# A change to a kernel

A Trainium2 kernel in Tile for eight cores. Each change is traced through the code before it is run; then its result is given, and at the end why.

## The inputs

From the reference program:

~~~python
kernel_name = 'mk_conv_preact_d2_conv_nchw192_122339'
~~~

The reference program's inputs, by name, type and shape, before any split over the cores:

~~~text
x: bfloat16 [2, 192, 64, 64]
L0_conv_w_qkv: bfloat16 [576, 192]
L0_conv_b_qkv: bfloat16 [576]
L0_conv_w_dw: bfloat16 [576, 1, 3, 3]
L0_conv_b_dw: bfloat16 [576]
L0_conv_w_proj: bfloat16 [192, 192]
L0_conv_b_proj: bfloat16 [192]
L0_conv_temperature: bfloat16 [4, 1, 1]
L1_conv_ln_w: bfloat16 [192]
L1_conv_ln_b: bfloat16 [192]
L1_conv_Wq: bfloat16 [192, 192]
L1_conv_Wk: bfloat16 [192, 192]
L1_conv_Wv: bfloat16 [192, 192]
L1_conv_w1: bfloat16 [1]
L1_conv_w2: bfloat16 [1]
~~~

## The kernel

This version passes the check below. Parts that the changes do not touch are left out, as marked.

~~~python
import numpy as np
import ml_dtypes
import concourse.bass as bass
import concourse.tile as tile
from concourse import mybir
F32 = mybir.dt.float32
BF = mybir.dt.bfloat16
AF = mybir.ActivationFunctionType
ALU = mybir.AluOpType
PSUM = bass.MemoryType.PSUM
ET = mybir.EngineType
C = 192
HD = 48
N = 4096
HC = 96
QC = 1024
EPS = 1e-5
def input_shard_spec():
    return {
        "x": ("core_a", None, None, None),
        "L0_conv_temperature": (("core_b", "hbm"), None, None),
    }
# ... lines 23 to 43 left out
def kernel(tc, ins, outs):
    nc = tc.nc
    V, A, T, G, S = nc.vector, nc.scalar, nc.tensor, nc.gpsimd, nc.sync
# ... lines 47 to 56 left out
    with (
        tc.tile_pool(name="ld", bufs=1) as ld,
# ... lines 59 to 61 left out
    ):
        xs = ld.tile([HC, 2, N], BF, name="xs")
# ... lines 64 to 67 left out
        cb = ld.tile([128, 644], BF, name="cb")
        A.dma_start(out=cb[:], in_=cb_d[:])
# ... lines 70 to 72 left out
        DUP = cb[0:48, 194:322]
        wq_sb = ld.tile([HD, 3, C], BF, name="wq_sb")
        for t in range(3):
            A.dma_start(out=wq_sb[:, t, :], in_=inp["L0_conv_w_qkv"][bass.ds(hidx * HD + t * C, HD), :])
        G6 = ld.tile([HC, 4, 96], F32, name="G6")
        A.dma_start(out=G6[:].rearrange("p k c -> p (k c)"), in_=cf_d[:, 0:384])
        prm = ld.tile([HD, 27], BF, name="prm")
# ... lines 80 to 82 left out
        b24 = ld.tile([24, 128], BF, name="b24")
        G.memset(b24[:], 0.0)
        G.dma_start(out=b24[0:12, 0:48], in_=inp["L0_conv_b_qkv"].rearrange("(r p) -> r p", p=48))
        G.dma_start(out=b24[12:24, 0:48], in_=inp["L0_conv_b_dw"].rearrange("(r p) -> r p", p=48))
        tempb = ld.tile([128, 1], BF, name="tempb")
        A.dma_start(out=tempb[:], in_=inp["L0_conv_temperature"].rearrange("a b c -> (a b c)").partition_broadcast(128))
        wp_sb = ld.tile([HC, 2, C], BF, name="wp_sb")
        S.dma_start(out=wp_sb[:], in_=inp["L0_conv_w_proj"].rearrange("(a p) c -> p a c", a=2))
        bp_sb = ld.tile([HC, 2], BF, name="bp_sb")
        S.dma_start(out=bp_sb[:], in_=inp["L0_conv_b_proj"].rearrange("(a p) -> p a", a=2))
        bdv_sb = ld.tile([HD, 4], BF, name="bdv_sb")
        S.dma_start(out=bdv_sb[:], in_=inp["L0_conv_b_dw"][2 * C:3 * C].rearrange("(h p) -> p h", h=4))
        w1_sb = ld.tile([HC, 3, 2, C], BF, name="w1_sb")
        for i, nme in enumerate(("Wq", "Wk", "Wv")):
            S.dma_start(out=w1_sb[:, i], in_=inp["L1_conv_" + nme].rearrange("(a p) c -> p a c", a=2))
        lnb_row = ld.tile([HC, 2, C], BF, name="lnb_row")
        S.dma_start(out=lnb_row[:, 0, :], in_=inp["L1_conv_ln_w"].partition_broadcast(HC))
        S.dma_start(out=lnb_row[:, 1, :], in_=inp["L1_conv_ln_b"].partition_broadcast(HC))
        lnb_col = ld.tile([HC, 2], BF, name="lnb_col")
        S.dma_start(out=lnb_col[:], in_=inp["L1_conv_ln_b"].rearrange("(a p) -> p a", a=2))
        w12 = ld.tile([128, 2], BF, name="w12")
        S.dma_start(out=w12[:, 0:1], in_=inp["L1_conv_w1"].partition_broadcast(128))
        S.dma_start(out=w12[:, 1:2], in_=inp["L1_conv_w2"].partition_broadcast(128))
        bad = ld.tile([128, 1], F32, name="bad")
        flag = ld.tile([1, 1], mybir.dt.int32, name="flag")
        def run(slow):
            sbc = tc.tile_pool(name="sbs" if slow else "sb", bufs=1)
            sb = sbc.__enter__()
            psc = tc.tile_pool(name="ps", bufs=1, space=PSUM)
            ps = psc.__enter__()
            def mt(name):
                return ps.tile([128, 512], F32, tag="m", name=name, bufs=2)
            def at_(name):
                return ps.tile([128, 512], F32, tag="acc", name=name, bufs=2)
            def st(name):
                return ps.tile([128, 2, 512], F32, tag="S", name=name, bufs=2)
            def mm(out, lhsT, rhs, start=True, stop=True, **kw):
                T.matmul(out, lhsT, rhs, start=start, stop=stop, **kw)
            l0c = tc.tile_pool(name="l0", bufs=1)
            l0 = l0c.__enter__()
            l0rc = tc.tile_pool(name="l0r", bufs=2)
            l0r = l0rc.__enter__()
            qkp = l0.tile([128, 66, 66], BF, name="qkp")
            vC = l0.tile([112, 66, 64], BF, name="vC")
            vA = l0.tile([112, 66, 64], BF, name="vA")
            vsb = l0.tile([128, 32, 64], BF, name="vsb")
            qd = l0.tile([128, 4, 2, 512], BF, name="qd")
            kh = l0.tile([128, 4, 512], BF, name="kh")
            if slow:
                G.memset(bad[:], 0.0)
            warm = sb.tile([128, 512], BF, name="warm")
            V.memset(warm[:], 0.0)
            WTr = sb.tile([HC, 2, 256], BF, name="WTr")
            V.memset(WTr[:], 0.0)
            dgv = sb.tile([112, 6, HD], BF, name="dgv")
# ... lines 138 to 148 left out
            G.memset(vA[64:112, :, 63:64], 0.0)
            def warmup(k, name):
                p = st(name)
                for i in range(k):
                    mm(p[:, i % 2, :], warm[:, 0:128], warm[:])
            st0 = sb.tile([HC, 12, 6], F32, name="st0")
            sA = sb.tile([HC, 2, 2], F32, name="sA")
            junk = l0.tile([HC, 1024], BF, name="junk")
            D2 = cb[:, 418:420]
            cmask = sb.tile([128, 1], F32, name="cmask")
            G.tensor_copy(cmask[:], cb[:, 546:547])
            def bnA(q):
                V.bn_stats(st0[:, q, :], xs[:, 0, q * 512:(q + 1) * 512])
            def actA(q):
                sl = slice(q * 1024, (q + 1) * 1024)
                A.activation(junk[:], xs[:, 1, sl], AF.Identity, accum_out=sA[:, 0, q - 2:q - 1])
                A.activation(junk[:], xs[:, 1, sl], AF.Square, accum_out=sA[:, 1, q - 2:q - 1])
# ... lines 166 to 178 left out
            actA(2)
            A.copy(WTv[:, :, 0:3, 0:48], pwv[:, :, :, 0:48])
            A.copy(WTv[:, :, 3, 0:48], pwv[:, :, 2, 0:48])
            V.tensor_copy(b24[:, 64:112], b24[:, 0:48])
            pp = mt("pprm")
            mm(pp[:, 0:27], DUP, prm[:])
            mm(pp[:, 32:56], b24[:], I128[0:24, 0:24])
            prmd = sb.tile([128, 33], F32, name="prmd")
            V.tensor_copy(prmd[:, 0:27], pp[:, 0:27])
            V.tensor_copy(prmd[:, 27:33].unsqueeze(2), pp[:, 32:56].rearrange("p (t g) -> p t g", g=4)[:, :, bass.ds(hidx, 1)])
            warmup(12, "w1")
            bnA(4)
            bnA(5)
            dg = sb.tile([128, 9, 64], BF, name="dg")
            for (r, t) in ((0, 0), (64, 1)):
                G.tensor_tensor(dg[r:r + 64], E64[r:r + 64].unsqueeze(1).to_broadcast([64, 9, 64]),
                                prmd[r:r + 64, t * 9:t * 9 + 9].unsqueeze(2).to_broadcast([64, 9, 64]), ALU.mult)
            wv9 = prmd[:, 18:27].rearrange("p (a b) -> p a b", b=3)
            for (r, dy, nd, dx, o) in ((0, 0, 1, 1, 0), (64, 1, 1, 1, 0), (0, 2, 1, 1, 1), (0, 0, 3, 0, 2), (64, 0, 3, 2, 2)):
                G.tensor_tensor(dgv[r:r + 48, o:o + nd, :], E64[r:r + 48, 0:48].unsqueeze(1).to_broadcast([48, nd, 48]),
                                wv9[r:r + 48, dy:dy + nd, dx:dx + 1].to_broadcast([48, nd, 48]), ALU.mult)
            actA(3)
            absT = sb.tile([128, 1], F32, name="absT")
            tempf = sb.tile([128, 1], F32, name="tempf")
            V.tensor_copy(tempf[:], tempb[:])
            V.scalar_tensor_tensor(absT[:], tempf[:], -1.0, tempf[:], ALU.mult, ALU.max)
            biasq = sb.tile([128, 1], F32, name="biasq")
            biask = sb.tile([128, 1], F32, name="biask")
            G.tensor_tensor(biasq[:], prmd[:, 30:31], cmask[:], ALU.add)
            if slow:
                G.tensor_copy(biask[:], cmask[:])
            else:
                G.tensor_tensor(biask[:], absT[:], cmask[:], ALU.mult)
                G.tensor_scalar(bad[:], absT[:], 30.0, 1.0, ALU.is_gt, ALU.mult)
# ... lines 213 to 215 left out
            def group_fin(p, name):
                g = sb.tile([HC, 2, 2], F32, name=name + "_g")
                V.tensor_copy(g[:].rearrange("p a s -> p (a s)"), p[0:96, 0:4])
                var = sb.tile([HC, 2], F32, name=name + "_v")
                V.tensor_tensor(var[:], g[:, :, 0], g[:, :, 0], ALU.mult)
                V.tensor_tensor(var[:], g[:, :, 1], var[:], ALU.subtract)
                V.tensor_scalar(var[:], var[:], 0.0, EPS, ALU.max, ALU.add)
                A.activation(var[:], var[:], AF.Ln)
                r = sb.tile([HC, 2], F32, name=name + "_r")
                A.activation(r[:], var[:], AF.Exp, scale=-0.5)
                return g[:, :, 0], r
            mv = sb.tile([HC, 2, 2], F32, name="mv")
            mq = sb.tile([HC, 2], F32, name="mq")
# ... lines 229 to 237 left out
            m0, r0 = group_fin(pg, "g0")
            warmup(8, "w2")
            WTs = sb.tile([HC, 2, 256], BF, name="WTs")
            V.tensor_scalar(WTs[:, 0, :], WTr[:, 0, :], r0[:, 0:1], None, ALU.mult)
            A.activation(WTs[:, 1, :], WTr[:, 1, :], AF.Identity, scale=r0[:, 1:2])
            mhl = sb.tile([HC, 2, 2], BF, name="mhl")
# ... lines 244 to 248 left out
            biasqk = sb.tile([128, 1], F32, name="biasqk")
# ... lines 250 to 255 left out
            biasv = sb.tile([128, 1], F32, name="biasv")
            V.tensor_tensor(biasv[:], prmd[:, 29:30], pbv[:, 0:1], ALU.subtract)
            V.tensor_tensor(biasv[:], biasv[:], pbv[:, 1:2], ALU.subtract)
            def pre_qk(c, p=None, act=False):
                p = mt(f"pqk{c}")[:] if p is None else p
                for a in range(2):
                    mm(p, WTs[:, a, 0:128], xs[:, a, c * 512:(c + 1) * 512], start=(a == 0), stop=(a == 1))
                o, i_ = qkp[:, 1 + 8 * c:9 + 8 * c, 1:65], p.rearrange("p (r w) -> p r w", r=8)
                if act:
                    A.activation(o, i_, AF.Identity, bias=biasqk[:])
                else:
                    V.tensor_scalar(o, i_, biasqk[:], None, ALU.add)
            def pre_v(c, p=None):
                p = mt(f"pv{c}")[:] if p is None else p
                for a in range(2):
                    mm(p, WTs[:, a, 128:256], xs[:, a, c * 512:(c + 1) * 512], start=(a == 0), stop=(a == 1))
                r0_, r1_ = 1 + 8 * c, 9 + 8 * c
                if c < 3:
                    A.activation(vC[0:64, r0_:r1_, :], p[0:64, :].rearrange("p (r w) -> p r w", r=8), AF.Identity, bias=biasv[0:64])
                else:
                    V.tensor_scalar(vC[0:64, r0_:r1_, :], p[0:64, :].rearrange("p (r w) -> p r w", r=8), biasv[0:64], None, ALU.add)
                G.tensor_copy(vC[64:112, r0_ - 1:r1_ - 1, :], vC[0:48, r0_:r1_, :])
                G.tensor_copy(vA[0:64, r0_:r1_, 1:64], vC[0:64, r0_:r1_, 0:63])
                G.tensor_copy(vA[64:112, r0_:r1_, 0:63], vC[0:48, r0_:r1_, 1:64])
            dws = {}
            def dw_taps(i, ks, mk=mt):
                if 0 in ks:
                    dws[i] = (mk(f"dq{i}"), mk(f"dk{i}"))
                pq, pk = dws[i]
                for k in ks:
                    dy, dx = k // 3, k % 3
                    for c in range(2):
                        r = (2 * i + c) * 8 + dy
                        for (pp_, p0) in ((pq, 0), (pk, 64)):
                            mm(pp_[64 * c:64 * c + 64, :], dg[p0:p0 + 64, k, :], qkp[p0:p0 + 64, r:r + 8, dx:dx + 64],
                               start=(k == 0), stop=(k == 8))
            def dw_ev(i):
                pq, pk = dws.pop(i)
                qr = l0r.tile([128, 512], BF, name="qr")
                kr = l0r.tile([128, 512], BF, name="kr")
                if i == 0:
                    A.activation(kr[:], pk[:], AF.Identity, bias=biask[:])
                V.tensor_scalar(qr[:], pq[:], biasq[:], None, ALU.add)
                if i > 0:
                    V.tensor_scalar(kr[:], pk[:], biask[:], None, ALU.add)
                sq = l0r.tile([128, 2, 512], BF, name="sq")
                V.tensor_tensor(sq[:, 0, :], qr[:], qr[:], ALU.mult)
                if i == 0:
                    A.activation(sq[:, 1, :], kr[:], AF.Square)
                else:
                    V.tensor_tensor(sq[:, 1, :], kr[:], kr[:], ALU.mult)
                dws[i] = (qr, kr, sq)
            def dw_norm(i):
                qr, kr, sq = dws[i]
                pn = mt(f"pn{i}")
                for w in range(2):
                    for t in range(4):
                        o = w * 8 + t * 2
                        mm(pn[:, o:o + 2], sq[0:112, w, t * 128:(t + 1) * 128], M2)
                rn = l0r.tile([128, 16], F32, name="rn")
                V.tensor_scalar(rn[:], pn[:, 0:16], 1e-24, None, ALU.max)
                dws[i] = (qr, kr, rn)
            def dw_rn(i):
                qr, kr, rn = dws[i]
                A.activation(rn[:], rn[:], AF.Ln, scale=float(2 ** 24))
                A.activation(rn[:], rn[:], AF.Exp, scale=-0.5)
                V.tensor_scalar(rn[:, 0:8], rn[:, 0:8], float(2 ** 12), None, ALU.mult)
                V.tensor_scalar(rn[:, 8:16], rn[:, 8:16], float(2 ** 12), tempf[:], ALU.mult, ALU.mult)
                R = l0r.tile([128, 16, 64], BF, name="R")
                V.tensor_copy(R[:, 8:16], rn[:, 8:16].unsqueeze(2).to_broadcast([128, 8, 64]))
                V.memset(R[:, 8:16, 48:49], 1.0)
                G.tensor_copy(R[:, 0:8], rn[:, 0:8].unsqueeze(2).to_broadcast([128, 8, 64]))
                G.memset(R[:, 0:8, 48:49], 1.0)
                dws[i] = (qr, kr, R)
            def dw_scale(i, ws=(1, 0)):
                qr, kr, R = dws[i]
                for w in ws:
                    raw = (qr, kr)[w]
                    pbc = mt(f"pbc{i}_{w}")
                    for t in range(4):
                        o = w * 8 + t * 2
                        mm(pbc[:, t * 128:(t + 1) * 128], R[:, o:o + 2, :].rearrange("p a b -> p (a b)"), I128)
                    if w == 0:
                        V.tensor_tensor(qd[:, i, 0, :], raw[:], pbc[:], ALU.mult)
                        V.tensor_copy(qd[0:64, i, 1, :], qd[64:128, i, 0, :])
                        V.tensor_copy(qd[64:128, i, 1, :], qd[0:64, i, 0, :])
                    else:
                        V.tensor_tensor(kh[:, i, :], raw[:], pbc[:], ALU.mult)
            def dw_v(i, half):
                if half == 0:
                    dws["v", i] = mt(f"dv{i}")
                pv = dws["v", i]
                for t in range(4 * half, 4 * half + 4):
                    r = (8 * i + t) * 2
                    for k, (src, dr) in enumerate(((vC, 0), (vC, 2), (vA, 0), (vA, 1), (vA, 2))):
                        mm(pv[:, t * 48:(t + 1) * 48], src[:, r + dr:r + dr + 2, :], dgv[:, k, :], start=(k == 0), stop=(k == 4))
                if half == 1:
                    dws.pop(("v", i))
                    V.tensor_copy(vsb[:, 8 * i:8 * i + 8, 0:48], pv[:, 0:384].rearrange("p (t c) -> p t c", t=8))
            acc_of, s_of, e_of = {}, {}, {}
            def avlag(n):
                vi = SEQ[n][0]
                m = n - VFIRST[vi]
                if vi == 0:
                    return 2
                return {0: 4, 1: 4, 2: 4, 3: 3, 4: 3, 5: 3}.get(m, 2)
            def emitS(n):
                vi, g, i, t, par = SEQ[n]
                s = st(f"s{n}")
                s_of[n] = s
                for c in range(2):
                    for r in range(2):
                        mm(s[64 * c:64 * c + 64, r, :],
                           kh[64 * r:64 * r + 64, i, t * 128 + 64 * c:t * 128 + 64 * c + 64],
                           qd[64 * r:64 * r + 64, g, par, :])
            def emitE(n):
                s = s_of.pop(n)
                e = l0r.tile([128, 1024], BF, name="e", bufs=7)
                e_of[n] = e
                sf = s[:].rearrange("p a b -> p (a b)")
                A.activation(e[:], sf, AF.Exp)
            def emitAV(n):
                vi, g, i, t, par = SEQ[n]
                first, last = n == VFIRST[vi], n == VLAST[vi]
                if first:
                    acc_of[vi] = (at_(f"acc{vi}a"), at_(f"acc{vi}b"))
                acc = acc_of[vi]
                e = e_of.pop(n)
                for b in range(2):
                    kt = 8 * i + 4 * b + t
                    col = 64 * (b ^ par)
                    for r in range(2):
                        mm(acc[r][col:col + 64, :], vsb[64 * r:64 * r + 64, kt, :], e[64 * r:64 * r + 64, b * 512:(b + 1) * 512],
                           start=first, stop=last)
            WpT = sb.tile([128, 4, C], BF, name="WpT")
            G.memset(WpT[:], 0.0)
            bpp = sb.tile([HC, 2], F32, name="bpp")
            Xcm = sb.tile([97, 2, N], BF, name="Xcm")
            S.dma_start(out=Xcm[96:97, 0, :], in_=one_d[:])
            xsq = sb.tile([HC, 2, N], BF, name="xsq")
            Xtm = sb.tile([128, 32, 194], BF, name="Xtm")
            G.memset(Xtm[:, :, 96:97], 1.0)
            G.memset(Xtm[:, :, 193:194], 1.0)
            gram = sb.tile([HC, 2, 97], F32, name="gram")
            def prep_proj(a):
                for hh in range(2):
                    p = mt(f"wpt{a}{hh}")
                    for h2 in range(2):
                        h = hh * 2 + h2
                        for r in (0, 64):
                            mm(p[r:r + 48, h2 * 96:h2 * 96 + 96], wp_sb[:, a, h * 48:(h + 1) * 48], I128[0:96, 0:96])
                    for r in (0, 64):
                        V.tensor_copy(WpT[r:r + 48, 2 * hh:2 * hh + 2, a * HC:(a + 1) * HC], p[r:r + 48, 0:192].rearrange("p (h c) -> p h c", h=2))
            def prep_projb():
                p = mt("pbp")
                for a in range(2):
                    for h in range(4):
                        mm(p[0:96, a:a + 1], WpT[0:48, h, a * HC:(a + 1) * HC], bdv_sb[:, h:h + 1], start=(h == 0), stop=(h == 3))
                V.tensor_tensor(bpp[:], p[0:96, 0:2], bp_sb[:], ALU.add)
            fin = {}
            s2g = [l0.tile([128, 512], F32, name=f"s2_{g}") for g in range(4)]
            s2b = [l0.tile([128, 512], BF, name=f"s2b_{g}") for g in range(4)]
            seen = set()
            def fin_acc(vi):
                g = VIS[vi][0]
                acc = acc_of.pop(vi)
                dst = s2b[g] if vi == LASTV[g] else s2g[g]
                if g in seen:
                    V.tensor_tensor(s2g[g][:], s2g[g][:], acc[0][:], ALU.add)
                    V.tensor_tensor(dst[:], s2g[g][:], acc[1][:], ALU.add)
                elif vi == 8:
                    for hh in range(2):
                        sl = slice(256 * hh, 256 * hh + 256)
                        A.copy(s2g[g][:, sl], acc[0][:, sl])
                        V.tensor_tensor(dst[:, sl], s2g[g][:, sl], acc[1][:, sl], ALU.add)
                else:
                    V.tensor_copy(s2g[g][:], acc[0][:])
                    V.tensor_tensor(dst[:], s2g[g][:], acc[1][:], ALU.add)
                seen.add(g)
            def fin_den(g):
                pd = mt(f"pd{g}")
                for t in range(4):
                    mm(pd[:, 2 * t:2 * t + 2], s2b[g][:, t * 128:(t + 1) * 128], D2)
                Rd = l0r.tile([128, 8], BF, name="rd")
                V.reciprocal(Rd[:], pd[:, 0:8])
                fin[g] = Rd
            def fin_send(g):
                s2, Rd = s2b[g], fin[g]
                pr_ = mt(f"prd{g}")
                for t in range(4):
                    for c in range(2):
                        mm(pr_[64 * c:64 * c + 64, t * 128:(t + 1) * 128], Rd[:, 2 * t + c:2 * t + c + 1].to_broadcast([128, 64]), I128)
                at = l0r.tile([128, 512], BF, name="at")
                V.tensor_tensor(at[:], s2[:], pr_[:], ALU.mult)
                ag = l0r.tile([128, 8, 512], BF, name="ag")
# ... lines 451 to 455 left out
            def fin_my(g):
                ag = fin[g]
                my = l0r.tile([128, 4, 512], BF, name="my")
                if g < 3:
                    G.tensor_copy(my[:], ag[:, bass.ds(bidx * 4, 4), :])
                else:
                    V.tensor_copy(my[:, 0:1], ag[:, bass.ds(bidx * 4, 1), :])
                    A.copy(my[:, 3:4], ag[:, bass.ds(bidx * 4 + 3, 1), :])
                    V.tensor_copy(my[:, 1:3], ag[:, bass.ds(bidx * 4 + 1, 2), :])
                fin[g] = my
            stL = sb.tile([HC, 2, 6], F32, name="stL")
            sL = sb.tile([HC, 2, 2], F32, name="sL")
            def fin_proj(g, a, hs=(0, 1, 2, 3)):
                my = fin[g]
                if 0 in hs:
                    mk = at_ if g == 3 and a == 1 else mt
                    fin[g, a] = [mk(f"pp{g}{a}{c}")[:] for c in range(2)]
                p = fin[g, a]
# ... lines 474 to 480 left out
                for c in range(2):
                    ch = 2 * g + c
                    sl = slice(ch * 512, (ch + 1) * 512)
                    if g == 3 and c == 1:
                        mm(p[c][0:96, :], I128[0:96, 0:96], xs[:, a, sl], start=False, stop=True)
                        A.activation(Xcm[0:96, a, sl], p[c][0:96, :], AF.Identity, bias=bpp[:, a:a + 1], accum_out=sL[:, a, 0:1])
                        A.activation(xsq[:, a, sl], Xcm[0:96, a, sl], AF.Square, accum_out=sL[:, a, 1:2])
                    else:
                        V.scalar_tensor_tensor(Xcm[0:96, a, sl], p[c][0:96, :], bpp[:, a:a + 1], xs[:, a, sl], ALU.add, ALU.add)
                        G.tensor_tensor(xsq[:, a, sl], Xcm[0:96, a, sl], Xcm[0:96, a, sl], ALU.mult)
                        if g == 3:
                            V.bn_stats(stL[:, a, :], Xcm[0:96, a, sl])
            def fin_tr(g, k):
# ... lines 494 to 501 left out
                if g == 3:
                    A.copy(o, i_)
                else:
                    V.tensor_copy(o, i_)
            def fin_gram(g, half):
# ... lines 507 to 516 left out
                if g == 0:
                    V.tensor_copy(gram[:], pv_)
                else:
                    V.tensor_tensor(gram[:], gram[:], pv_, ALU.add)
            e1p = sb.tile([HC, 2, 2], F32, name="e1p")
            def gram_sums(src, dst):
                gtmp = sb.tile([HC, 2, 96], F32, name="gtmp" + ("p" if dst is e1p else "s"))
                V.tensor_tensor(gtmp[:], src[:, :, 0:96], I128[0:96, 0:96].unsqueeze(1).to_broadcast([96, 2, 96]), ALU.mult)
                V.tensor_copy(dst[:, :, 0:1], src[:, :, 96:97])
                V.reduce_sum(dst[:, :, 1], gtmp[:], axis=mybir.AxisListType.X)
            def stat_prev():
                gram_sums(gram[:], e1p)
            Wc = sb.tile([HC, 3, 2, C], BF, name="Wc")
            M1T = sb.tile([HC, 2, 2, 97], BF, name="M1T")
            M1Z = sb.tile([HC, 2, C], BF, name="M1Z")
            WvT = sb.tile([HC, 2, C], BF, name="WvT")
            qb = sb.tile([HC, 2, 2], F32, name="qb")
            qbb = sb.tile([HC, 2, 2], BF, name="qbb")
            czq = sb.tile([97, 2], F32, name="czq")
            czb = sb.tile([HC, 2], BF, name="czb")
            WvTh = sb.tile([97, 2, C], BF, name="WvTh")
            ab = sb.tile([128, 2], F32, name="ab")
            tmpw = sb.tile([HC, 2, C], F32, name="tmpw")
            e12 = sb.tile([128, 2], F32, name="e12")
            mx = sb.tile([128, 1], F32, name="mx")
            def prep_ab(k):
                if k == 0:
                    V.tensor_tensor(mx[:], w12[:, 0:1], w12[:, 1:2], ALU.max)
                    V.tensor_scalar(e12[:], w12[:], mx[:], None, ALU.subtract)
                elif k == 1:
                    A.activation(e12[:], e12[:], AF.Exp)
                else:
                    V.tensor_tensor(mx[:], e12[:, 0:1], e12[:, 1:2], ALU.add)
                    V.reciprocal(mx[:], mx[:])
                    V.tensor_scalar(ab[:], e12[:], mx[:], None, ALU.mult)
            sm = sb.tile([HC, 2], F32, name="sm")
            def prep_w(i):
                G.tensor_tensor(tmpw[:], w1_sb[:, i], lnb_row[:, 0:1, :].to_broadcast([HC, 2, C]), ALU.mult)
                V.reduce_sum(sm[:], tmpw[:], axis=mybir.AxisListType.X)
                V.tensor_scalar(sm[:], sm[:], 1.0 / C, None, ALU.mult)
                G.tensor_tensor(Wc[:, i], tmpw[:], sm[:].unsqueeze(2).to_broadcast([HC, 2, C]), ALU.subtract)
            def prep_q(i):
                G.tensor_tensor(tmpw[:], w1_sb[:, i], lnb_row[:, 1:2, :].to_broadcast([HC, 2, C]), ALU.mult)
                V.reduce_sum(qb[:, i, :], tmpw[:], axis=mybir.AxisListType.X)
                V.tensor_copy(qbb[:, i, :], qb[:, i, :])
            def prep_m(dst):
                l, r_ = (0, 1) if dst == "T" else (1, 0)
                p = mt("pm" + dst)
                for cc_ in range(2):
                    for d in range(2):
                        mm(p[0:96, cc_ * 192:(cc_ + 1) * 192], Wc[:, l, d, cc_ * HC:(cc_ + 1) * HC], Wc[:, r_, d, :], start=(d == 0), stop=(d == 1))
                if dst == "T":
                    V.tensor_copy(M1T[:].rearrange("p a b c -> p (a b) c")[:, :, 0:96], p[0:96, 0:384].rearrange("p (k c) -> p k c", k=4))
                else:
                    V.tensor_copy(M1Z[:].rearrange("p a c -> p (a c)"), p[0:96, 0:384])
            def prep_s():
# ... lines 573 to 577 left out
                    for d in range(2):
                        mm(p[0:96, 2 + cc_:3 + cc_], Wc[:, 1, d, cc_ * HC:(cc_ + 1) * HC], qbb[:, 0, d:d + 1], start=(d == 0), stop=(d == 1))
                V.tensor_copy(M1T[:, :, 1, 96], p[0:96, 0:2])
                V.tensor_copy(czq[0:96, :], p[0:96, 2:4])
                V.tensor_copy(czb[:], p[0:96, 2:4])
                p = mt("pkc")
                for d in range(2):
                    mm(p[96:97, 0:1], qbb[:, 0, d:d + 1], qbb[:, 1, d:d + 1], start=(d == 0), stop=(d == 1), tile_position=(0, 96))
                V.tensor_copy(czq[96:97, 1:2], p[96:97, 0:1])
            wvT = sb.tile([HC, 2, C], BF, name="wvT")
            def prep_v(k):
                if k < 2:
                    p = mt(f"pwvT{k}")
                    for cc_ in range(2):
                        for d in range(2):
                            w_ = Wc[:, 2, d, cc_ * HC:(cc_ + 1) * HC] if k == 0 else w1_sb[:, 2, d, cc_ * HC:(cc_ + 1) * HC]
                            mm(p[0:96, cc_ * 192 + d * 96:cc_ * 192 + (d + 1) * 96], w_, I128[0:96, 0:96])
                    V.tensor_copy((WvT, wvT)[k][:].rearrange("p a c -> p (a c)"), p[0:96, 0:384])
                    return
                p = mt("pvb")
                for cc_ in range(2):
                    mm(p[96:97, 0:192], lnb_col[:, cc_:cc_ + 1], wvT[:, cc_, :], start=(cc_ == 0), stop=(cc_ == 1), tile_position=(0, 96))
                V.tensor_copy(WvTh[96:97, 1, :], p[96:97, 0:192])
            def true_max0(g):
                mx = l0r.tile([128, 2, 512], BF, name="mx0")
                first = [True, True]
                for i in range(4):
                    for t in range(4):
                        for par in range(2):
                            s = st("smx")
                            for c in range(2):
                                for r in range(2):
                                    mm(s[64 * c:64 * c + 64, r, :], kh[64 * r:64 * r + 48, i, t * 128 + 64 * c:t * 128 + 64 * c + 64],
                                       qd[64 * r:64 * r + 48, g, par, :])
                            for r in range(2):
                                b = r ^ par
                                if first[b]:
                                    V.tensor_copy(mx[:, b, :], s[:, r, :])
                                else:
                                    V.tensor_tensor(mx[:, b, :], mx[:, b, :], s[:, r, :], ALU.max)
                                first[b] = False
                mc = l0r.tile([128, 8], BF, name="mc0")
                for b in range(2):
                    p = mt("pmx")
                    for t in range(4):
                        mm(p[:, t * 128:(t + 1) * 128], mx[:, b, t * 128:(t + 1) * 128], I128)
                    V.reduce_max(mc[:, 4 * b:4 * b + 4], p[:].rearrange("p (t k) -> p t k", t=4), axis=mybir.AxisListType.X)
                p = mt("pmr")
                mm(p[0:8, 0:128], mc[:], I128)
                mr = l0r.tile([8, 128], BF, name="mr0")
                V.tensor_copy(mr[:], p[0:8, 0:128])
                for r in range(2):
                    for par in range(2):
                        b = r ^ par
                        S.dma_start(out=qd[48 + 64 * r:49 + 64 * r, g, par, :].rearrange("o (j t) -> o j t", j=4), in_=mr[4 * b:4 * b + 4, :])
            pre_qk(0)
            pre_qk(1, act=True)
            pre_qk(2, at_("pqa2")[:])
            pv01 = st("pv01")
            for c in range(2):
                pre_v(c, pv01[:, c, :])
            dw_taps(0, range(9))
            dw_ev(0)
            pv2 = st("pv2")
            pre_v(2, pv2[:, 0, :])
            pre_qk(3, pv2[:, 1, :], act=True)
            pre_qk(4, at_("pqa4")[:], act=True)
            warmup(3, "w3")
            dw_norm(0)
            dw_rn(0)
            dw_v(0, 0)
            dw_v(0, 1)
            warmup(4, "w4")
            dw_scale(0)
            VIS = [(0, (0, 1)), (1, (0, 1)), (0, (2,)), (1, (2,)), (0, (3,)), (2, (0, 1)), (1, (3,)), (2, (2, 3)), (3, (0, 1, 2, 3))]
            LASTV = {g: vi for vi, (g, _) in enumerate(VIS)}
            SEQ, VFIRST, VLAST = [], {}, {}
            for vi, (g, bl) in enumerate(VIS):
                VFIRST[vi] = len(SEQ)
                for i in bl:
                    for t in range(4):
                        for par in range(2):
                            SEQ.append((vi, g, i, t, par))
                VLAST[vi] = len(SEQ) - 1
            bg = {}
            def at_step(n, *fs):
                bg.setdefault(n, []).extend(fs)
            conv = {}
            def at_conv(n, *fs):
                conv.setdefault(n, []).extend(fs)
            for q in range(3):
                at_conv(q, lambda q=q: dw_taps(1, range(3 * q, 3 * q + 3)))
            at_conv(2, lambda: dw_ev(1))
            at_conv(4, lambda: dw_norm(1), lambda: pre_v(3))
            at_conv(5, lambda: dw_rn(1))
            at_conv(6, lambda: dw_scale(1, (1,)))
            at_conv(7, lambda: pre_v(4))
            at_conv(10, lambda: dw_scale(1, (0,)))
            at_conv(8, lambda: dw_v(1, 0))
            at_conv(9, lambda: dw_v(1, 1))
            for (b, i) in ((10, 2), (27, 3)):
                at_conv(b + 0, lambda i=i: pre_qk(2 * i + 1))
                at_conv(b + 1, lambda i=i: pre_v(2 * i + 1))
                if i < 3:
                    at_conv(b + 2, lambda i=i: pre_qk(2 * i + 2))
                    at_conv(b + 3, lambda i=i: pre_v(2 * i + 2))
                o = b + 4
                for q in range(5):
                    at_conv(o + q, lambda i=i, q=q: dw_taps(i, range(2 * q, min(9, 2 * q + 2))))
                at_conv(o + 4, lambda i=i: dw_ev(i))
                at_conv(o + 7, lambda i=i: dw_norm(i))
                at_conv(o + 8, lambda i=i: dw_v(i, 0))
                at_conv(o + 9, lambda i=i: dw_rn(i))
                at_conv(o + 10, lambda i=i: dw_v(i, 1))
                at_conv(o + 12, lambda i=i: dw_scale(i, (1,)))
                at_conv(o + 13, lambda i=i: dw_scale(i, (0,)))
            at_step(45, lambda: prep_proj(0))
            at_step(47, lambda: prep_proj(1))
            at_step(51, prep_projb)
            for vi in range(8):
                at_step(VLAST[vi] + 2, lambda vi=vi: fin_acc(vi))
            FS = {0: (60, 62, 69, (72, 73, 74, 75), (77, 78, 83, 84), (87, 88)),
                  1: (84, 86, 92, (94, 95, 96, 97), (99, 100, 104, 105), (107, 108)),
                  2: (101, 103, 109, (111, 112, 113, 114), (116, 117, 118, 119), (121, 122))}
            for g in range(3):
                sd, ss, sm_, sp, sx, sg = FS[g]
                at_step(sd, lambda g=g: fin_den(g))
                at_step(ss, lambda g=g: fin_send(g))
                at_step(sm_, lambda g=g: fin_my(g))
                for a in range(2):
                    for hh in range(2):
                        at_step(sp[2 * a + hh], lambda g=g, a=a, hh=hh: fin_proj(g, a, (2 * hh, 2 * hh + 1)))
                for k in range(4):
                    at_step(sx[k], lambda g=g, k=k: fin_tr(g, k))
                for k in range(2):
                    at_step(sg[k], lambda g=g, k=k: fin_gram(g, k))
            at_step(125, lambda: stat_prev())
            for k in range(3):
                at_step(56 + 5 * k, lambda k=k: prep_ab(k))
            for k, f in ((44, lambda: prep_w(0)), (46, lambda: prep_w(1)), (49, lambda: prep_w(2)), (53, lambda: prep_q(0)), (55, lambda: prep_q(1)),
                         (53, lambda: prep_m("T")), (54, lambda: prep_m("Z")), (63, lambda: prep_v(0)), (64, lambda: prep_v(1)), (65, lambda: prep_s()), (68, lambda: prep_v(2))):
                at_step(k, f)
            if slow:
                for n in sorted(conv):
                    for f in conv[n]:
                        f()
                conv = {}
                for g in range(4):
                    true_max0(g)
            for n in conv:
                bg[n] = conv[n] + bg.get(n, [])
            NS = 128
            emitS(0)
            emitS(1)
            avq = []
            for n in range(NS):
                emitE(n)
                while avq and n >= avq[0] + avlag(avq[0]):
                    emitAV(avq.pop(0))
                avq.append(n)
                for f in bg.pop(n, ()):
                    f()
                if n + 2 < NS:
                    emitS(n + 2)
            assert not bg, bg
            while avq:
                emitAV(avq.pop(0))
            fin_acc(8)
            warmup(6, "wa")
            fin_den(3)
            fin_send(3)
            warmup(16, "wb")
            fin_my(3)
            fin_proj(3, 0)
            fin_proj(3, 1)
            mvL = sb.tile([HC, 2, 2], F32, name="mvL")
            mqL = sb.tile([HC, 2], F32, name="mqL")
            for a in range(2):
                V.bn_aggr(mvL[:, a, :], stL[:, a, :])
            V.tensor_tensor(mqL[:], mvL[:, :, 0], mvL[:, :, 0], ALU.mult)
            V.tensor_tensor(mvL[:, :, 1], mqL[:], mvL[:, :, 1], ALU.add)
            pgL = mt("pgL")
            mm(pgL[0:96, 0:4], G6[:, 2, :], e1p[:].rearrange("p a s -> p (a s)"), start=True, stop=False)
            mm(pgL[0:96, 0:4], G6[:, 3, :], mvL[:].rearrange("p a s -> p (a s)"), start=False, stop=False)
            mm(pgL[0:96, 0:4], G6[:, 2, :], sL[:].rearrange("p a s -> p (a s)"), start=False, stop=True)
            m1, r1 = group_fin(pgL, "g1")
            for k in range(4):
                fin_tr(3, k)
            l0rc.__exit__(None, None, None)
            l0c.__exit__(None, None, None)
            psc.__exit__(None, None, None)
            l1c = tc.tile_pool(name="l1", bufs=1, reuse_waits="tile")
            l1 = l1c.__enter__()
            l1rc = tc.tile_pool(name="l1r", bufs=2, reuse_waits="tile")
            l1r = l1rc.__enter__()
            psc = tc.tile_pool(name="ps1", bufs=1, space=PSUM, reuse_waits="tile")
            ps1 = psc.__enter__()
            def tt_(name):
                return ps1.tile([128, 512], F32, tag="t", name=name, bufs=4)
            def ut_(name):
                return ps1.tile([128, 512], F32, tag="u", name=name, bufs=4)
            rm = sb.tile([HC, 2], F32, name="rm")
            V.tensor_tensor(rm[:], r1[:], m1, ALU.mult)
            Xg = l1.tile([HC, 2, QC], BF, name="Xg")
            def make_xg(n):
                for a in range(2):
                    V.tensor_scalar(Xg[:, a, n * 512:(n + 1) * 512], Xcm[0:96, a, bass.ds(hidx * QC + n * 512, 512)],
                                    r1[:, a:a + 1], rm[:, a:a + 1], ALU.mult, ALU.subtract)
            wst = sb.tile([HC, 2, 2], BF, name="wst")
            wsq = sb.tile([HC, 2, 2], BF, name="wsq")
            r2 = sb.tile([HC, 3, 2], F32, name="r2")
            cst = sb.tile([HC, 2, 2], F32, name="cst")
            rmh = sb.tile([HC, 2, 2], BF, name="rmh")
            onesf = sb.tile([HC, 128], F32, name="onesf")
# ... lines 792 to 806 left out
            cbc = sb.tile([128, 2], F32, name="cbc")
            A.copy(cbc[:], pc[:, 0:2])
            def tok_mm(p, k, sl):
                for a in range(2):
                    mm(p[:, 2 * k:2 * k + 2], Xcm[0:96, a, sl], wst[:, a, :], start=(a == 0), stop=False)
                for a in range(2):
                    mm(p[:, 2 * k:2 * k + 2], xsq[:, a, sl], wsq[:, a, :], start=False, stop=(a == 1))
            def tok_var(p, k, name):
                mu = sb.tile([128, k], F32, name=name + "_mu")
                e2 = sb.tile([128, k], F32, name=name + "_e2")
                pv_ = p[:, 0:2 * k].rearrange("p (j s) -> p j s", s=2)
                V.tensor_scalar(mu[:], pv_[:, :, 0], cbc[:, 0:1], None, ALU.add)
                V.tensor_scalar(e2[:], pv_[:, :, 1], cbc[:, 1:2], None, ALU.add)
                V.tensor_tensor(mu[:], mu[:], mu[:], ALU.mult)
                V.tensor_tensor(e2[:], e2[:], mu[:], ALU.subtract)
                V.tensor_scalar(e2[:], e2[:], 0.0, EPS, ALU.max, ALU.add)
                A.activation(e2[:], e2[:], AF.Ln)
                return e2
            Qa = l1.tile([97, 2, QC], BF, name="Qa")
            zst = {}
            def own_stats(n):
                p = tt_(f"pown{n}")
                for t in range(4):
                    tok_mm(p, t, bass.ds(hidx * QC + n * 512 + t * 128, 128))
                lnq = tok_var(p, 4, f"own{n}")
                Rq = l1r.tile([128, 4], BF, name="Rq")
                A.activation(Rq[:], lnq[:], AF.Exp, scale=-0.5)
                zst[n] = Rq
            def zmm(n, jc):
                p = ut_(f"pq{n}{jc}") if n == 0 else tt_(f"pq{n}{jc}")
                for a in range(2):
                    mm(p[0:97, :], M1T[:, a, jc, :], Xg[:, a, n * 512:(n + 1) * 512], start=(a == 0), stop=(a == 1))
                return p
            def rbc_of(n):
                Rq = zst.pop(n)
                p = tt_(f"pbq{n}")
                for t in range(4):
                    mm(p[0:97, t * 128:(t + 1) * 128], Rq[:, t:t + 1].to_broadcast([128, 97]), I128)
                rbc = l1r.tile([97, 512], F32, name="rbc")
                A.copy(rbc[:], p[0:97, :])
                return rbc
            def qa_fin(n, jc, p, rbc):
                qt_ = l1r.tile([97, 512], F32, name="qt_")
                V.tensor_tensor(qt_[:], p[0:97, :], rbc[:], ALU.mult)
                if jc == 1:
                    A.activation(Qa[:, jc, n * 512:(n + 1) * 512], qt_[:], AF.Identity, scale=rcol[:, jc:jc + 1], bias=czr[:, jc:jc + 1])
                else:
                    V.tensor_scalar(Qa[:, jc, n * 512:(n + 1) * 512], qt_[:], rcol[:, jc:jc + 1], czr[:, jc:jc + 1], ALU.mult, ALU.add)
            rstd = sb.tile([128, 32], F32, name="rstd")
            rstd15 = sb.tile([128, 32], F32, name="rstd15")
            nlr = sb.tile([128, 32], F32, name="nlr")
            stdb = sb.tile([128, 32], BF, name="stdb")
            def key_mm(j0, j1):
                p = tt_(f"ptk{j0}")
                for j in range(j0, j1):
                    tok_mm(p, j - j0, slice(j * 128, (j + 1) * 128))
                return p
            def key_stats(p, j0, j1):
                lv = tok_var(p, j1 - j0, f"key{j0}")
                A.activation(stdb[:, j0:j1], lv[:], AF.Exp, scale=0.5)
                A.activation(rstd[:, j0:j1], lv[:], AF.Exp, scale=-0.5)
                A.activation(rstd15[:, j0:j1], lv[:], AF.Exp, scale=-0.75)
                V.tensor_scalar(nlr[:, j0:j1], lv[:], -0.5, None, ALU.mult)
                V.tensor_copy(Xtm[:, j0:j1, 193], stdb[:, j0:j1])
            def warm1(k, name):
                p = ut_(name)
                for i in range(k):
                    mm(p[:], warm[:, 0:128], warm[:])
# ... lines 875 to 883 left out
            for z in range(2):
                for hl in range(2):
                    mm(pwz[96:97, 8:9], rmh[:, z, hl:hl + 1], czb[:, z:z + 1], start=(k == 0), stop=(k == 3), tile_position=(0, 96), skip_group_check=True)
                    k += 1
            A.copy(M1T[:, :, 0, 96], pwz[0:96, 0:2])
            A.copy(czq[96:97, 0:1], pwz[96:97, 8:9])
            pk0 = key_mm(0, 8)
            rcol = sb.tile([97, 2], F32, name="rcol")
            G.memset(rcol[:], 1.0)
            G.tensor_copy(rcol[0:96, :], r1[:])
            czr = sb.tile([97, 2], F32, name="czr")
# ... lines 895 to 902 left out
            for hf in range(2):
                p = ut_(f"pst{hf}")
                for t in range(4):
                    mm(p[96:97, t * 128:(t + 1) * 128], stdb[:, hf * 4 + t:hf * 4 + t + 1], I128, tile_position=(0, 96))
                A.copy(Xcm[96:97, 1, hf * 512:(hf + 1) * 512], p[96:97, :])
            warm1(6, "we")
            def late_k():
                pk1 = key_mm(8, 32)
                key_stats(pk1, 8, 32)
                pt = tt_("pstd")
                mm(pt[0:24, 0:128], stdb[:, 8:32], I128)
                stdT = sb.tile([24, 128], BF, name="stdT")
                V.tensor_copy(stdT[:], pt[0:24, 0:128])
                S.dma_start(out=Xcm[96:97, 1, 1024:4096].rearrange("o (j t) -> o j t", j=24), in_=stdT[:])
            r1p = sb.tile([HC, 2], F32, name="r1p")
            base = l1.tile([HC, 2, QC], F32, name="base")
            def late_a():
                make_xg(1)
                own_stats(1)
            def late_b():
                rbc = rbc_of(1)
                for jc in range(2):
                    qa_fin(1, jc, zmm(1, jc), rbc)
            def late_c():
                for a in range(2):
                    V.tensor_scalar(WvTh[0:96, a, :], WvT[:, a, :], r1[:, a:a + 1], None, ALU.mult)
                pr = tt_("pr")
                k = 0
                for a in range(2):
                    for hl in range(2):
                        mm(pr[96:97, 0:192], rmh[:, a, hl:hl + 1], WvT[:, a, :], start=(k == 0), stop=(k == 3), tile_position=(0, 96))
                        k += 1
                V.tensor_copy(WvTh[96:97, 0, :], pr[96:97, 0:192])
            def late_d():
                V.tensor_scalar(r1p[:], r1[:], 1.0, None, ALU.add)
                for a in range(2):
                    V.tensor_scalar(base[:, a, :], Xcm[0:96, a, bass.ds(hidx * QC, QC)], r1p[:, a:a + 1], rm[:, a:a + 1], ALU.mult, ALU.subtract)
            s1, e1, racc = {}, {}, {}
            CH = [(0, 512), (512, 256), (768, 256)]
            STEPS = [(n, jj) for n in range(len(CH)) for jj in range(16)]
            mb = []
            def true_max1(n):
                q0, w = CH[n]
                mx = l1r.tile([128, 512], BF, name="mx1")
                for j in range(32):
# ... lines 948 to 950 left out
                    if j == 0:
                        V.tensor_scalar(mx[:, 0:w], s[:, 0:w], rstd[:, j:j + 1], None, ALU.mult)
                    else:
                        V.scalar_tensor_tensor(mx[:, 0:w], s[:, 0:w], rstd[:, j:j + 1], mx[:, 0:w], ALU.mult, ALU.max)
                m_ = l1.tile([128, w], F32, name=f"mb{n}")
                for t in range(w // 128):
                    p = tt_("pmx1")
                    mm(p[:, 0:128], mx[:, t * 128:(t + 1) * 128], I128)
                    mc = l1r.tile([128, 1], F32, name="mc1")
                    V.reduce_max(mc[:], p[:, 0:128], axis=mybir.AxisListType.X)
                    mcb = l1r.tile([128, 128], BF, name="mcb")
                    V.tensor_copy(mcb[:], mc[:].to_broadcast([128, 128]))
                    p = tt_("pmb1")
                    mm(p[:, 0:128], mcb[:], I128)
                    V.tensor_copy(m_[:, t * 128:(t + 1) * 128], p[:, 0:128])
                mb.append(m_)
            def S1(k):
                n, jj = STEPS[k]
                q0, w = CH[n]
                s1[k] = []
                for b in range(2):
                    j = jj * 2 + b
                    s = tt_(f"t{n}_{j}")
                    for a in range(2):
                        mm(s[:, 0:w], Xcm[0:97, a, j * 128:(j + 1) * 128], Qa[:, a, q0:q0 + w], start=(a == 0), stop=(a == 1))
                    s1[k].append(s)
            def E1(k):
# ... lines 978 to 980 left out
                e = l1r.tile([128, 2, 512], BF, name="e1", bufs=3)
                rr = l1r.tile([128, 2, 512], BF, name="rr", bufs=3)
                r2t = l1r.tile([128, 2, 512], BF, name="r2t", bufs=3)
                def ex(b):
                    j = jj * 2 + b
                    if slow:
                        sh = l1r.tile([128, 512], F32, name="sh")
                        V.scalar_tensor_tensor(sh[:, 0:w], s[b][:, 0:w], rstd[:, j:j + 1], mb[n][:], ALU.mult, ALU.subtract)
                        A.activation(e[:, b, 0:w], sh[:, 0:w], AF.Exp, bias=nlr[:, j:j + 1])
                        return
                    A.activation(e[:, b, 0:w], s[b][:, 0:w], AF.Exp, bias=nlr[:, j:j + 1], scale=rstd[:, j:j + 1])
                def re(b):
                    j = jj * 2 + b
                    V.tensor_scalar(rr[:, b, 0:w], s[b][:, 0:w], rstd15[:, j:j + 1], 0.0, ALU.mult, ALU.max)
# ... lines 995 to 1015 left out
            def U1(n):
                q0, w = CH[n]
                acc = racc.pop(n)
                U = l1r.tile([128, 4, 194], BF, name="U")
                cn = l1r.tile([128, 4], F32, name="cn")
                dn = l1r.tile([128, 4], F32, name="dn")
                tmp = l1r.tile([128, 4, 194], F32, name="utmp")
# ... lines 1023 to 1027 left out
                lo = l1r.tile([128, 4], F32, name="lo")
                hi = l1r.tile([128, 4], F32, name="hi")
# ... lines 1030 to 1039 left out
            def O1(n):
                q0, w = CH[n]
                last = n == len(CH) - 1
                U = outq.pop(n)
                UT = l1r.tile([97, 2, 512], BF, name="UT")
                for kc in range(2):
                    pu = tt_(f"pu{n}{kc}")
                    for qt in range(w // 128):
                        mm(pu[0:97, qt * 128:(qt + 1) * 128], U[:, qt, kc * 97:(kc + 1) * 97], I128)
                    (V.tensor_copy if kc == 0 else A.copy)(UT[:, kc, 0:w], pu[0:97, 0:w])
                ex_ = 2 if last else 0
                otf = l1r.tile([HC, 2 * w + ex_], BF, name=f"ot{n}", bufs=1)
                ot = otf[:, 0:2 * w].rearrange("p (a f) -> p a f", a=2)
                if last:
                    badb = l1r.tile([128, 2], BF, name="badb", bufs=1)
                    V.tensor_copy(badb[:], bad[:].to_broadcast([128, 2]))
                    pf = tt_("pf")
                    mm(pf[0:96, 0:2], cb[:, 548:644], badb[:])
# ... lines 1058 to 1063 left out
                og = l1r.tile([HC, 8, 2 * w + ex_], BF, name=f"og{n}", bufs=1)
# ... lines 1065 to 1069 left out
                for b in range(2):
                    for a in range(2):
                        eng = S if not last else (S, A, G, S)[2 * b + a]
                        eng.dma_start(out=ov[b, a, :, :, q0:q0 + w], in_=og[:, 4 * b:4 * b + 4, a * w:(a + 1) * w])
                if last and not slow:
                    fs = sb.tile([1, 1], F32, name="fs")
# ... lines 1076 to 1110 left out
~~~

## The check

Each version is built for the chip and then run in the instruction-level simulator with its race detector on. The run must end, and the outputs must be finite and agree with the reference within bounds. A version can fail by a data race, a semaphore race, a deadlock, NaN or inf, wrong values, a read of memory that it has not written, or a refusal by the build. The simulator fills memory that was never written with NaN and refuses most reads of bytes that still belong to an earlier tile. Tile gives a tile its slot at its first write; tiles of one tag take their slots in the order in which the code first writes them, while other ready work may be reordered; a deadlock over slots is found when the kernel is built. The race detector takes semaphore waits and drains, with what follows from them, as order. Queue order serves between TensorE's matmuls and transposes, except in the row-tile case below; on another engine it does not order a compute instruction's write after an earlier compute instruction's read, whatever the distance. It also counts as data races, when nothing orders them, two engines on one PSUM bank and 32-partition quadrant, reads included; two matmuls from different row tiles of one tiling mode into one bank and quadrant; and two Pool instructions in which different Q7 cores both read or both write the same 16 partitions, the cores being counted from each operand's start partition. A wait on an engine's compute instruction covers its earlier compute instructions. Most reads of SBUF or PSUM bytes last written under another tensor's name are refused, padding included.

## Change 1, to the kernel above

~~~diff
--- before.py
+++ after.py
@@ -324,8 +324,9 @@
                 R = l0r.tile([128, 16, 64], BF, name="R")
                 V.tensor_copy(R[:, 8:16], rn[:, 8:16].unsqueeze(2).to_broadcast([128, 8, 64]))
                 V.memset(R[:, 8:16, 48:49], 1.0)
-                G.tensor_copy(R[:, 0:8], rn[:, 0:8].unsqueeze(2).to_broadcast([128, 8, 64]))
-                G.memset(R[:, 0:8, 48:49], 1.0)
+                e_ = V if i == 0 else G
+                e_.tensor_copy(R[:, 0:8], rn[:, 0:8].unsqueeze(2).to_broadcast([128, 8, 64]))
+                e_.memset(R[:, 0:8, 48:49], 1.0)
                 dws[i] = (qr, kr, R)
             def dw_scale(i, ws=(1, 0)):
                 qr, kr, R = dws[i]
@@ -338,7 +339,7 @@
                     if w == 0:
                         V.tensor_tensor(qd[:, i, 0, :], raw[:], pbc[:], ALU.mult)
                         V.tensor_copy(qd[0:64, i, 1, :], qd[64:128, i, 0, :])
-                        V.tensor_copy(qd[64:128, i, 1, :], qd[0:64, i, 0, :])
+                        (A.copy if i == 0 else V.tensor_copy)(qd[64:128, i, 1, :], qd[0:64, i, 0, :])
                     else:
                         V.tensor_tensor(kh[:, i, :], raw[:], pbc[:], ALU.mult)
             def dw_v(i, half):
@@ -640,15 +641,14 @@
             dw_ev(0)
             pv2 = st("pv2")
             pre_v(2, pv2[:, 0, :])
+            dw_norm(0)
+            dw_rn(0)
             pre_qk(3, pv2[:, 1, :], act=True)
             pre_qk(4, at_("pqa4")[:], act=True)
-            warmup(3, "w3")
-            dw_norm(0)
-            dw_rn(0)
             dw_v(0, 0)
+            dw_scale(0)
             dw_v(0, 1)
-            warmup(4, "w4")
-            dw_scale(0)
+            dw_taps(1, range(4), at_)
             VIS = [(0, (0, 1)), (1, (0, 1)), (0, (2,)), (1, (2,)), (0, (3,)), (2, (0, 1)), (1, (3,)), (2, (2, 3)), (3, (0, 1, 2, 3))]
             LASTV = {g: vi for vi, (g, _) in enumerate(VIS)}
             SEQ, VFIRST, VLAST = [], {}, {}
@@ -665,14 +665,12 @@
             conv = {}
             def at_conv(n, *fs):
                 conv.setdefault(n, []).extend(fs)
-            for q in range(3):
-                at_conv(q, lambda q=q: dw_taps(1, range(3 * q, 3 * q + 3)))
-            at_conv(2, lambda: dw_ev(1))
-            at_conv(4, lambda: dw_norm(1), lambda: pre_v(3))
-            at_conv(5, lambda: dw_rn(1))
+            at_conv(0, lambda: dw_taps(1, range(4, 7)))
+            at_conv(1, lambda: dw_taps(1, range(7, 9)), lambda: dw_ev(1))
+            at_conv(4, lambda: dw_norm(1))
+            at_conv(5, lambda: dw_rn(1), lambda: pre_v(3))
             at_conv(6, lambda: dw_scale(1, (1,)))
             at_conv(7, lambda: pre_v(4))
-            at_conv(10, lambda: dw_scale(1, (0,)))
             at_conv(8, lambda: dw_v(1, 0))
             at_conv(9, lambda: dw_v(1, 1))
             for (b, i) in ((10, 2), (27, 3)):
@@ -696,9 +694,9 @@
             at_step(51, prep_projb)
             for vi in range(8):
                 at_step(VLAST[vi] + 2, lambda vi=vi: fin_acc(vi))
-            FS = {0: (60, 62, 69, (72, 73, 74, 75), (77, 78, 83, 84), (87, 88)),
-                  1: (84, 86, 92, (94, 95, 96, 97), (99, 100, 104, 105), (107, 108)),
-                  2: (101, 103, 109, (111, 112, 113, 114), (116, 117, 118, 119), (121, 122))}
+            FS = {0: (60, 62, 69, (74, 75, 77, 78), (79, 80, 83, 84), (86, 87)),
+                  1: (85, 87, 92, (93, 94, 99, 100), (105, 106, 107, 108), (109, 110)),
+                  2: (101, 103, 110, (112, 113, 115, 116), (118, 119, 120, 121), (122, 123))}
             for g in range(3):
                 sd, ss, sm_, sp, sx, sg = FS[g]
                 at_step(sd, lambda g=g: fin_den(g))
~~~

### Trace

1. The diff, hunk by hunk.
 - `dw_rn`: for i = 0, R[:, 0:8] and its column 48 move from Pool to Vector (SBUF, tag R).
 - `dw_scale`: for i = 0, the copy into qd[64:128, 0, 1, :] moves from Vector to ScalarE.
 - Prologue: `dw_norm(0)` and `dw_rn(0)` move ahead of `pre_qk(3)`. Warm-ups w3 and w4 go (PSUM tag S). `dw_scale(0)` now sits between the halves of `dw_v(0, ...)` (tag m). `dw_taps(1, range(4), at_)` is added (tag acc).
 - Conv table: taps 4 to 6 at step 0, taps 7 and 8 with `dw_ev(1)` at step 1, `dw_norm(1)` at 4, `dw_rn(1)` and `pre_v(3)` at 5. The line `at_conv(10, lambda: dw_scale(1, (0,)))` is deleted.
 - FS: step numbers for g = 0, 1, 2 change (tags m, my, ag and others).

2. R for i = 0. `e_.tensor_copy(R[:, 0:8], ...)` reads rn[:, 0:8], F32 in SBUF, and writes BF in SBUF; the memset follows on column 48. Both are ordinary Vector operations with one input or none. Does the overlapping memset race with the copy? Both are accesses of one tile R, so Tile's dependency tracking puts the wait between them, and the matmul in `dw_scale` reads R after both. Closed.

3. The ScalarE copy. It reads qd[0:64, 0, 0, :], written by `V.tensor_tensor(qd[:, i, 0, :], ...)`, and writes qd[64:128, 0, 1, :]. Source and destination are SBUF with 64 partitions each, starting at 0 and 64. The Vector copy beside it writes partitions 0 to 63 of the same slice, so the two writes are disjoint. The RAW on the multiply is a tile dependency across engines. Closed.

4. Prologue order. `dw_norm(0)` needs sq from `dw_ev(0)`, which is still earlier. `pre_qk(3, pv2[:, 1, :])` uses the second bank of pv2, whose first write is still `pre_v(2, pv2[:, 0, :])`. The removed warm-ups wrote S tiles that nothing read.

5. Tag m around `dw_v`. Is there a slot cycle? dv0 takes one of two slots in half 0 and keeps it until `V.tensor_copy(vsb...)` after half 1. Between them pbc0_1 takes the other slot and is released by the kh multiply; pbc0_0 then takes that slot and is released by the qd multiply. Neither multiply depends on dv0. With slots drawn from a free pool, two suffice, and no cycle appears.

6. Tag acc. pqa2 and pqa4 are evacuated by their `pre_qk` calls. dq1 and dk1 then take both slots. Taps 0 to 3 open the groups with `start=(k == 0)`; later calls do not contain 0, so they reuse `dws[i]`, and k = 8 closes at step 1. `dw_ev(1)` at step 1 reads both. When does acc0 first need a slot? avlag is 2 for vi = 0, so `emitAV(0)` comes at n = 2, after step 1's background work. The order is taps, evacuation, accumulator; no cycle. The rows read are r = 16 + dy and 24 + dy, at most 24 + 2 + 7 = 33; `pre_qk(4)` writes rows 33 to 40 before the added taps. Covered.

7. Conv steps for i = 1, against their consumers.
 - kh[:, 1] is read first by S(8), since SEQ entries 8 to 15 have vi = 0, i = 1. `emitS(8)` is issued in iteration 6 after its background work, and step 6 holds `dw_scale(1, (1,))`. Written in time.
 - vsb blocks 8 to 15 are read from AV(8) on, at n = 10 or later; `dw_v(1, 1)` is at step 9.
 - `dw_v(1, ...)` reads v rows up to 30 + 2 + 1 = 33; `pre_v(4)` at step 7 writes vC[0:64] rows 33 to 40, and `pre_v(3)` at step 5 rows 25 to 32. In time.

8. The deleted line. Does something else write qd[:, 1, :, :]? The only writers of qd in the common path are the three lines under `if w == 0` in `dw_scale(i, ws)`. The calls that remain are `dw_scale(0)` with ws = (1, 0); `dw_scale(1, (1,))`, which takes only the `else` branch and writes kh; and the loop over i = 2 and 3, with (1,) and then (0,). Thus qd indices 0, 2 and 3 are written and index 1 is not. No memset of qd is printed near its allocation; lines 138 to 148 are left out.

9. Could the omitted lines initialise qd? An unseen line cannot be assumed. Even with a zero fill there, the true q for group 1 would be absent, so the result would be wrong. In the passing version the deleted call at step 10 supplies these bytes.

10. The reader. VIS[1] = (1, (0, 1)), so SEQ entries 16 to 31 have g = 1. `emitS(16)` runs in iteration 14 with i = 0, t = 0, par = 0, and its matmuls take `qd[64 * r:64 * r + 64, g, par, :]` = qd[0:64, 1, 0, :] and qd[64:128, 1, 0, :]. Those are 512 BF columns per partition, none written. The middle trip n = 40 (vi = 3) and n = 72 (vi = 6) read the same slices. Nothing after n = 14 fills them. In the slow path `true_max0(1)` reads qd[:, 1] too; its DMA fills only rows 48 and 112, after its own matmuls read rows 0 to 47 and 64 to 111.

11. Can later work hide it? `emitE(16)` takes Exp of these scores, `emitAV(16)` sums them into acc1, and `fin_acc(1)` puts them in s2g[1], which goes through `fin_send(1)` toward the outputs. No path drops group 1. The bytes are the simulator's NaN fill.

12. FS. g = 0 projections at 74, 75 and 77, 78 keep each pair adjacent; likewise 93, 94 and 99, 100, and 112, 113 and 115, 116. `fin_acc(4)` is at 57, before `fin_den(0)` at 60; `fin_acc(6)` at 81, before 85; `fin_acc(7)` at 97, before 101. gram for g = 2 ends at 123, before `stat_prev` at 125. fin_tr, fin_gram, fin_send and fin_proj are partly left out, so their inner lines are not judged.

13. Weighing. Slots, engine moves and FS close on the printed lines. The missing `dw_scale(1, (0,))` is certain on every schedule: the score matmul at n = 16 reads qd[:, 1] with no writer. NaN downstream would be the consequence, and the unwritten read is met first. The forecast is a read of never-written memory.

Verdict before the run: it reads memory that it has not written, or goes out of bounds (chance of passing: 3 in 100).

### Result

The version read memory that it had not written, or went out of bounds.

~~~text
concourse.bass_interp.WorkerFailure: Worker process crashed during simulation: 1 (exit code 1), 2 (exit code 1), 3 (exit code 1), 4 (exit code 1), 5 (exit code 1), 6 (exit code 1), 7 (exit code 1), 8 (exit code 1)
Worker 1 raised RuntimeError: Attempt to read data for sbuf tensor qd_166 (id: 26) accessed memory that's uninitialized
(The other workers' errors are in this exception's `raised`, and on stderr.)
~~~

## Trying a fix

Steps 8 and 10 of the trace already found this fault. The message names `qd_166`, the tile `qd`: index 1 has lost its writer, `dw_scale(1, (0,))`, and `emitS(16)` reads it. The call returns at step 10, where its slot use is known; `i` = 2 and 3 keep theirs.

~~~diff
--- before.py
+++ after.py
@@ -672,4 +672,5 @@
             at_conv(6, lambda: dw_scale(1, (1,)))
             at_conv(7, lambda: pre_v(4))
+            at_conv(10, lambda: dw_scale(1, (0,)))
             at_conv(8, lambda: dw_v(1, 0))
             at_conv(9, lambda: dw_v(1, 1))
~~~

The call writes both parities of `qd[:, 1]` at step 10, before `emitS(16)` in iteration 14, and in the slow path before `true_max0(1)`. Its `pbc1_0` takes an m slot after `dw_v(1, 1)` has released dv1 at step 9, and `pre_qk(5)` follows it as before. The remaining risk is a second fault in the new prologue or in the FS steps, whose inner lines are partly left out; the printed lines show no slot cycle there. Chance of passing: 88 in 100.

The patched version passed the check.

The patched version passed, so `qd[:, 1]` has its writer back and the forecast's second fault did not appear; it was not run on a chip. The patch cures the fault by supplying the missing data. It gives up no part of the change except the deletion itself. The moves to Vector and ScalarE, the new prologue order and the FS numbers passed together, and no run tested one of them alone. The printed lines show no other index left without its call.

## Why change 1 failed

Memory must be written before it is read: the check states the rule, and the run enforced it. Before the change, the deferred call `dw_scale(1, (0,))` at step 10 wrote `qd[:, 1]`, four iterations before `emitS(16)` is issued. The change deleted that call, and no other call in the common path writes index 1.

By the code a chip would be harmed too (not run): group 1's scores would be computed from whatever SBUF held, and `fin_send(1)` carries that group on.

The trace in hindsight. The forecast was right. Step 8 decided it by listing the remaining `dw_scale` calls and finding no writer for qd index 1; step 10 found the reader, n = 16 issued at n = 14.

Step 11's NaN fill agrees with the check, but the route downstream that it follows was never run: the message shows the read itself refused, as step 13 expected.

Step 9's doubt about left-out lines 138 to 148 is settled: the message shows that they did not initialise all the bytes read. Step 5 rested on a guess about the slot pool; the build that reached simulation and the patched version's pass settle it, with step 6's acc order. Step 12 left parts unjudged; the patched version passed with the new FS numbers in place.

To carry over. When a schedule table of deferred calls is rearranged, list for each index and each branch argument the calls that remain, and match every slice that a later step reads to one of them.
